# A change to a kernel

A Trainium2 kernel in raw Bass. Each change is traced through the code before it is run; then its result is given, and at the end why.

## The inputs

From the reference program:

~~~python
kernel_name = 'mk_gnn_preln_d4_gnn_r32_cd8cd6'
~~~

The reference program's inputs, by name, type and shape:

~~~text
x: float32 [3125, 128]
src: int32 [100000]
dst: int32 [100000]
edge_attr_16: float32 [100000, 16]
edge_attr_3: float32 [100000, 3]
L0_gnn_W_msg1: float32 [259, 128]
L0_gnn_b_msg1: float32 [128]
L0_gnn_W_msg2: float32 [128, 128]
L0_gnn_b_msg2: float32 [128]
L0_gnn_W_gate: float32 [256, 128]
L0_gnn_b_gate: float32 [128]
L0_gnn_W_upd1: float32 [256, 128]
L0_gnn_b_upd1: float32 [128]
L0_gnn_W_upd2: float32 [128, 128]
L0_gnn_b_upd2: float32 [128]
L0_gnn_ln_gamma: float32 [128]
L0_gnn_ln_beta: float32 [128]
L1_gnn_Ws: float32 [5, 128, 128]
L1_gnn_bs: float32 [5, 128]
L1_gnn_ews: float32 [5, 128, 16]
L1_gnn_ebs: float32 [5, 128]
L2_gnn_W1: float32 [128, 256]
L2_gnn_a1_src: float32 [256]
L2_gnn_a1_dst: float32 [256]
L2_gnn_b1: float32 [256]
L2_gnn_W2: float32 [256, 128]
L2_gnn_a2_src: float32 [128]
L2_gnn_a2_dst: float32 [128]
L2_gnn_b2: float32 [128]
L3_gnn_W: float32 [128, 128]
L3_gnn_att: float32 [4, 64]
~~~

## The kernel

This version passes the check below. Parts that the changes do not touch are left out, as marked.

~~~python
import concourse.bass as bass
from concourse import mybir
from contextlib import ExitStack
N, D, E = 3125, 128, 100000
P = 125
NT = N // P
EP = 128
ET = 4
CE = EP * ET
NC = 196
TILES = NC * ET
WD = 25
NW = N // WD
# ... lines 14 to 16 left out
KEYS = NT * WD
# ... lines 18 to 20 left out
AW = 1 + 16
MW = AW + D
RING = 3
# ... lines 24 to 33 left out
RMAX = bass.bass_isa.ReduceOp.max
# ... lines 35 to 43 left out
def bcast(ap, n, m):
    return ap.unsqueeze(2).broadcast_to([ap.shape[0], n, m])
def prepare(nc, t, a, keep):
    with ExitStack() as ctx:
        sb = lambda n, s, d: ctx.enter_context(nc.sbuf_tensor("A_" + n, s, d))
        pb = lambda n, s, d: ctx.enter_context(nc.psum_tensor("A_" + n, s, d))
# ... lines 50 to 70 left out
        step_id, left = sb("step_id", [EP, STEPS], F32), sb("left", [HP, 2, STEPS], F16)
        ones, one_row, third = sb("ones", [HP, EP], F16), sb("one_row", [P, NT], F32), sb("third", [EP, 2], F32)
# ... lines 73 to 75 left out
        psC = pb("psC", [EP, 512], F32)
        (wloads, wc_in, feat_in, src_in, dst_in, last_in, iotas, chain, var_ready, std_ready, shift_ready, h_ready, hT_ps, hT_ready, pq_ps,
         p_ready, q_based, q_hi, q_rest, q_mid, q_ready, left_ready, cnt_ready, row_ready, row_stored, leave_ready, leave_stored, one_ready,
         stored, tabled, zeroed, feat_hi, feat_rest, feat_mid, feat_lo, feat_stored, wp_ready, pad_stored) = (sem(n) for n in (
            "wloads", "wc_in", "feat_in", "src_in", "dst_in", "last_in", "iotas", "chain", "var_ready", "std_ready", "shift_ready",
            "h_ready", "hT_ps", "hT_ready", "pq_ps", "p_ready", "q_based", "q_hi", "q_rest", "q_mid", "q_ready", "left_ready", "cnt_ready",
# ... lines 82 to 91 left out
        def _(sp):
# ... lines 93 to 101 left out
            for g in range(G):
# ... lines 103 to 105 left out
                sp.wait_ge(p_ready, g + 1)
# ... lines 107 to 112 left out
            for m in range(3):
                sp.dma_start(t["Q"][m, N:N + 3 * WD, :], q_part[m][(G - 1) % 2][0:3 * WD, 0, :]).then_inc(pad_stored, 16)
# ... lines 115 to 122 left out
        def _(pool):
            i = nc.gpsimd.iota
            kw = dict(allow_small_or_imprecise_dtypes=True)
            i(edges_of[:, :], pattern=[[WD, NW - 1]], base=WD, channel_multiplier=0, **kw).then_inc(iotas, 1)
# ... lines 127 to 130 left out
            i(keep["iota_d"][:, :], pattern=[[1, WD]], base=0, channel_multiplier=0, **kw).then_inc(iotas, 1)
# ... lines 132 to 135 left out
        def _(act):
# ... lines 137 to 168 left out
            def p_tiles(g):
# ... lines 170 to 173 left out
                nc.scalar.copy(p_out[g % 2][:, 0:n, :], psP[g % 2][:, 0:n, :]).then_inc(p_ready, 1)
# ... lines 175 to 180 left out
            zero_from = keep["iota_d"][:, 0:1].broadcast_to([EP, N])
# ... lines 182 to 186 left out
            for q in range(2):
                act.dma_start(t["leave"][q * HP:(q + 1) * HP].unsqueeze(1), leave_i[:, q:q + 1]).then_inc(leave_stored, 16)
# ... lines 189 to 191 left out
            act.dma_start(t["row"][0:TILES * EP].rearrange("(p i) -> p i", i=TILES), keep["lo"][:]).then_inc(row_stored, 16)
            act.dma_start(t["row"][TILES * EP:].rearrange("(p i) -> p i", p=2), keep["lo"][0:2, 0:3 * CE // 2]).then_inc(row_stored, 16)
            act.dma_start(dst[:], a["dst_p"]).then_inc(dst_in, 16)
            for g in range(G):
# ... lines 196 to 203 left out
                if g == 0:
                    act.wait_ge(leave_stored, 32)
                    act.dma_start(keep["leave"][:, :], t["leave"].unsqueeze(0)).then_inc(stored, 16)
# ... lines 207 to 218 left out
        def _(pe):
# ... lines 220 to 233 left out
            for g, (i0, n) in enumerate(groups):
# ... lines 235 to 237 left out
                if g >= 2:
                    pe.wait_ge(p_ready, g - 1)
                    pe.wait_ge(q_based, g - 1)
                for q in range(n):
                    c = slice(q * P, (q + 1) * P)
# ... lines 243 to 246 left out
        def _(dve):
# ... lines 248 to 261 left out
            def spread(g):
                i0, n = groups[g]
                c = slice(i0, i0 + n)
# ... lines 265 to 273 left out
            def q_first(g):
                n = groups[g][1]
                dve.wait_ge(pq_ps, g + 1)
                v.tensor_tensor(q_f[:, 0:n, :], psQ[g % 2][:, 0:n, :], b1[:].unsqueeze(1).broadcast_to([P, n, D]), ALU.add).then_inc(q_based, 1)
# ... lines 278 to 286 left out
            def windows(of, scale, shift):
                link(v.tensor_scalar(win[:], of, scale, shift, ALU.mult, ALU.add))
                link(v.tensor_scalar(win[:], win[:], ROUND, None, ALU.add))
                link(v.tensor_scalar(win[:], win[:], -ROUND, None, ALU.add))
            four = lambda x: x.rearrange("p (c t) -> p c t", t=ET)
            key, place = keep["ab"][:, :, 0:ET], keep["ab"][:, :, ET:2 * ET]
            def identities():
                dve.wait_ge(iotas, 5)
                link(v.tensor_copy(keep["ident32"][:], keep["iota_lo"]))
                link(v.tensor_scalar(keep["ident32"][:], keep["ident32"][:], keep["rowid"][:], None, ALU.is_equal))
# ... lines 297 to 311 left out
            def weight_parts():
# ... lines 313 to 317 left out
                for n in range(2):
                    last = v.tensor_scalar(third[:, n:n + 1], keep["rowid"][:], float(WD * (n + 1)), float(-WD), ALU.is_ge, ALU.mult)
# ... lines 320 to 322 left out
            def step_tables():
# ... lines 324 to 326 left out
                link(v.memset(keep["same"][0:WD, :], 0.0))
                link(v.tensor_tensor(keep["same"][0:WD, 1:STEPS], keep["far"][0:WD, 1:STEPS], keep["far"][0:WD, 0:STEPS - 1], ALU.is_equal))
                link(v.tensor_scalar(keep["base"][0:3 * WD, :], keep["far"][0:3 * WD, :], float(WD), float(-HALF_N), ALU.mult, ALU.add))
# ... lines 330 to 335 left out
            def edge_tables():
                dve.wait_ge(dst_in, 32)
                dve.wait_ge(src_in, 16)
                windows(dst[:], 1.0 / WD, -12.0 / WD)
                link(v.scalar_tensor_tensor(out=place, in0=four(win[:]), scalar=float(FAR - WD), in1=four(dst[:]), op0=ALU.mult, op1=ALU.add))
# ... lines 341 to 343 left out
                v.scalar_tensor_tensor(out=key, in0=four(win[:]), scalar=float(WD), in1=place, op0=ALU.mult, op1=ALU.add).then_inc(tabled, 1)
# ... lines 345 to 366 left out
def edge_loop(nc, t, a, keep):
    with ExitStack() as ctx:
        sb = lambda n, s, d: ctx.enter_context(nc.sbuf_tensor("B_" + n, s, d))
        pb = lambda n, s, d: ctx.enter_context(nc.psum_tensor("B_" + n, s, d))
        sem = lambda n: ctx.enter_context(nc.semaphore("B_" + n))
        two = lambda n, s, d: [sb(f"{n}{u}", s, d) for u in range(2)]
        V = 4
        U = 2 * V
        KQ = 3 * WD
        K = KQ + 27
        CT = keep["CT_all"][:, 0:NT * N].rearrange("p (s d) -> p s d", d=N)
        rel = two("rel", [EP, 2 * ET], F32)
        hot_m, hot_lo = two("hot_m", [EP, ET, HOT], F16), two("hot_lo", [EP, ET, EP], F16)
        hot_d = [sb(f"hot_d{u}", [EP, ET, WD], F32) for u in range(V)]
        place, qw = two("place", [KQ, V * CE], F16), two("qw", [K, V, D], BF16)
        hT = [sb(f"hT{u}", [K, CE], BF16) for u in range(V)]
        attr = two("attr", [EP, V, ET, 16], F32)
        pg = sb("pg", [EP, RING, ET, D], F32)
        msg = [sb(f"msg{u}", [EP, ET, MW], F32) for u in range(V)]
        prev, sums = two("prev", [WD, MW], F32), two("sums", [WD, V, MW], F32)
        psE = [pb(f"psE{u}", [EP, ET, D], F32) for u in range(2)]
        psC = [[pb(f"psC{u}{b}", [EP, 512], F32) for b in range(2)] for u in range(2)]
        psG = [pb(f"psG{u}", [WD, 512], F32) for u in range(2)]
        four_in = [sem(f"four_in{u}") for u in range(2)]
        feat_in = [sem(f"feat_in{u}") for u in range(V)]
        sums_stored = [sem(f"sums_stored{u}") for u in range(2)]
        landed = keep["landed"]
        (fixed, primed, rel_ready, hT_ready, hot_ready, q_ps, c_ps, g_ps, pre_ready, relu_done, c_out, g_out, p_ready, attr_used, go) = (sem(n) for n in (
            "fixed", "primed", "rel_ready", "hT_ready", "hot_ready", "q_ps", "c_ps", "g_ps", "pre_ready", "relu_done", "c_out", "g_out", "p_ready", "attr_used", "go"))
        row_v = t["row"].rearrange("(o e) -> o e", o=1)
        feat_v = t["feat"].rearrange("r m f e -> (r m f) e")
        block = ctx.enter_context(nc.Block())
        def window(k, c):
            if isinstance(k, int) and k == 0:
                return 0
            return nc.s_assert_within(k - c, 0, NW - 1, skip_runtime_bounds_check_because="each step before this one left a chunk or a window, so the step less its chunk is its window")
        def ahead(c, c0):
            return nc.s_assert_within(c - c0, 0, V - 1, skip_runtime_bounds_check_because="a step leaves at most one chunk, and the fourth step has three before it")
        def steps(eng, body):
            for u in range(U):
                body(u, u, 0)
            with eng.Fori(1, STEPS // U - 1) as i:
                for u in range(U):
                    body(i * U + u, u, i)
            for u in range(U):
                body(STEPS - U + u, u, STEPS // U - 1)
        def chunk(eng, k):
            return eng.value_load(keep["chunk_of"][0:1, bass.ds(k, 1)], min_val=0, max_val=NC - 1)
        @block.sync
        def _(sp):
            for u in range(2):
                for s in range(V):
                    sp.dma_start(qw[u][KQ:K, s, :], t["wq"]).then_inc(fixed, 16)
            def body(k, u, i):
                f, b = u % V, u // V
                c = chunk(sp, k)
                if f == 0:
                    sp.wait_ge(q_ps, k + V)
                    sp.wait_ge(attr_used, k + V)
                    sp.dma_start(place[b][:], row_v[:, bass.ds(c * CE, V * CE)].broadcast_to([KQ, V * CE])).then_inc(four_in[b], 16)
                    w0 = window(k, c)
                    for m in range(3):
                        q_rows = t["Q"][m, bass.ds(w0 * WD, V * WD), :].rearrange("(w r) n -> r w n", r=WD)
                        sp.dma_start(qw[b][m * WD:(m + 1) * WD, :, :], q_rows).then_inc(four_in[b], 16)
                    sp.dma_start(attr[b][:], a["attr16"][:, bass.ds(c, V), :, :]).then_inc(four_in[b], 16)
                sp.wait_ge(q_ps, k + 5)
                sp.dma_start(hT[f][KQ:K, :], feat_v[:, bass.ds(c * CE, CE)]).then_inc(feat_in[f], 16)
            steps(sp, body)
        @block.gpsimd
        def _(pool):
            for c in range(NC):
                if c >= RING:
                    gone = pool.value_load(keep["leave"][0:1, c - RING:c - RING + 1], min_val=0, max_val=STEPS - 1)
                    pool.wait_ge(pre_ready, gone + 3)
                    pool.sem_inc(go, 1)
                for q in range(ET):
                    nc.gpsimd.indirect_dma_start(
                        out=pg[:, c % RING, q, :], out_offset=None, in_=t["P"],
                        in_offset=bass.IndirectOffsetOnAxis(ap=keep["src"][:, c * ET + q:c * ET + q + 1], axis=0),
                    ).then_inc(landed[c % 2], 16)
                if c:
                    pool.wait_ge(landed[(c - 1) % 2], 16 * ET * ((c - 1) // 2 + 1))
                    pool.sem_inc(p_ready, 1)
            pool.wait_ge(landed[(NC - 1) % 2], 16 * ET * ((NC - 1) // 2 + 1))
            pool.sem_inc(p_ready, 1)
        @block.vector
        def _(dve):
            v = nc.vector
            dve.sem_inc(pre_ready, 2)
            dve.sem_inc(attr_used, 2 * V)
            for u in range(2):
                v.memset(prev[u][:], 0.0)
                v.memset(sums[u][:], 0.0)
            for u in range(V):
# ... lines 461 to 470 stand in the diff
                v.tensor_scalar(rel[b][:], keep["ab"][:, bass.ds(c, 1), :].squeeze(1), keep["far"][:, bass.ds(k, 1)], None, ALU.subtract).then_inc(rel_ready, 1)
                if f == 0:
                    chunks["first"] = c
                    dve.wait_ge(four_in[j], i * 80 + 80)
# ... lines 475 to 505 stand in the diff
        def _(act):
            act.sem_inc(g_out, 1)
            act.sem_inc(c_out, 4)
            for u in range(2):
                act.sem_inc(sums_stored[u], 16)
            act.wait_ge(primed, 1)
            chunks = {}
            def take_sums(k, u, i, c, c0):
                b, f, j = u % 2, u % V, u // V
                at = 0 if f == 0 else ahead(f + c0, c)
                act.wait_ge(g_ps, k + 5)
                nc.scalar.activation(prev[b][:], psG[b][:, 0:MW], ACT.Copy, scale=keep["same"][0:WD, bass.ds(k + 1, 1)])
                nc.scalar.copy(sums[j][:, bass.ds(at, 1), :].squeeze(1), psG[b][:, 0:MW]).then_inc(g_out, 1)
                if f == V - 1:
                    act.wait_ge(g_out, k + 2)
                    act.wait_ge(sums_stored[1 - j], i * 16 + 16 + 16 * j)
                    out_rows = t["S"][bass.ds(window(k - f, c0) * WD, V * WD), :].rearrange("(w r) n -> r w n", r=WD)
                    act.dma_start(out_rows, sums[j][:]).then_inc(sums_stored[j], 16)
            def body(k, u, i):
                b, f = u % 2, u % V
                c = chunks[u] = chunk(act, k)
                w = window(k, c)
                act.wait_ge(pre_ready, k + 3)
                nc.scalar.activation(msg[f][:, :, 17:MW], msg[f][:, :, 17:MW], ACT.Relu).then_inc(relu_done, 1)
                if u:
                    take_sums(k - 1, u - 1, i, chunks[u - 1], chunks[(u - 1) // V * V])
                elif not (isinstance(k, int) and k == 0):
                    take_sums(k - 1, U - 1, i - 1, chunk(act, k - 1), chunk(act, k - V))
                for s in range(2):
                    act.wait_ge(c_ps, k * 2 + s + 5)
                    s0, n = s * HALF[0], HALF[s]
                    nc.scalar.copy(CT[:, s0:s0 + n, bass.ds(w * WD, WD)], psC[b][s][:, 0:n * WD].rearrange("p (s d) -> p s d", d=WD)).then_inc(c_out, 1)
            steps(act, body)
            take_sums(STEPS - 1, U - 1, STEPS // U - 1, chunks[U - 1], chunks[V])
            for u in range(2):
                act.wait_ge(sums_stored[u], 16 * (STEPS // U) + 16)
        @block.tensor
        def _(pe):
            pe.sem_inc(q_ps, 2 * V)
            pe.sem_inc(c_ps, 4)
            pe.sem_inc(g_ps, 4)
            pe.wait_ge(fixed, 32 * V)
            pe.wait_ge(primed, 1)
            chunks = {}
            def query(k, u):
                b, f, j = u % 2, u % V, u // V
                c = chunks[u] = chunk(pe, k)
                if f == 0:
                    chunks["first"] = c
                at = 0 if f == 0 else ahead(f + chunks["first"], c)
                pe.wait_ge(hT_ready, k + 1)
                pe.wait_ge(pre_ready, k + 1)
                for q in range(ET):
                    last = nc.tensor.matmul(psE[b][:, q, :], hT[f][:, q * EP:(q + 1) * EP], qw[j][:, bass.ds(at, 1), :].squeeze(1), start=True, stop=True)
                last.then_inc(q_ps, 1)
            def counts(k, u):
                b = u % 2
                pe.wait_ge(hot_ready, k + 1)
                for s in range(2):
                    s0, n = s * HALF[0], HALF[s]
                    pe.wait_ge(c_out, k * 2 + s + 1)
                    for q in range(ET):
                        nc.tensor.matmul(psC[b][s][:, 0:n * WD], hot_lo[b][:, q, :], hot_m[b][:, q, s0 * WD:(s0 + n) * WD], start=q == 0, stop=False)
            def carry(k, u):
                b = u % 2
                w = window(k, chunks[u])
                for s in range(2):
                    s0, n = s * HALF[0], HALF[s]
                    pe.wait_ge(c_out, k * 2 + s + 3)
                    nc.tensor.matmul(psC[b][s][:, 0:n * WD], keep["ident16"][:], CT[:, s0:s0 + n, bass.ds(w * WD, WD)], start=False, stop=True).then_inc(c_ps, 1)
            def sum_up(k, u):
                b, f = u % 2, u % V
                pe.wait_ge(relu_done, k + 1)
                pe.wait_ge(g_out, k + 1)
                for q in range(ET):
                    nc.tensor.matmul(psG[b][:, 0:MW], hot_d[f][:, q, :], msg[f][:, q, :], start=q == 0, stop=False)
                nc.tensor.matmul(psG[b][:, 0:MW], keep["ident32"][0:WD, 0:WD], prev[1 - b][:], start=False, stop=True).then_inc(g_ps, 1)
            query(0, 0)
            def body(k, u, i):
                if u == 0 and not (isinstance(k, int) and k == 0):
                    chunks[0] = chunks["first"] = chunk(pe, k)
                counts(k, u)
                if not (isinstance(k, int) and k == STEPS - 1):
                    query(k + 1, (u + 1) % U)
                if not (isinstance(k, int) and k == 0):
                    sum_up(k - 1, (u + U - 1) % U)
                carry(k, u)
            steps(pe, body)
            sum_up(STEPS - 1, U - 1)
def node_update(nc, t, a, keep):
    with ExitStack() as ctx:
        sb = lambda n, s, d: ctx.enter_context(nc.sbuf_tensor("C_" + n, s, d))
        pb = lambda n, s, d: ctx.enter_context(nc.psum_tensor("C_" + n, s, d))
# ... lines 599 to 614 left out
        s, sT, eT = two("s", [P, 4, MW], F32), sb("sT", [D, GC], F32), two("eT", [AW, GC], F32)
# ... lines 616 to 618 left out
        psX = pb("psX", [AW, 512], F32)
        psO = [pb(f"psO{u}", [P, 4, D], F32) for u in range(2)]
        (loads, wT_ps, wT_out, w_ps, w_out, turned, hT_out, u_ps, g_ps, up_out, gate_out, v_ps, new_ready, back_ps, shift1, normed1,
         x_based, x_ready, shift2, h_ready, chain, diag, sT_out, eT_out, x_in, x_stored, var1, std1, var2, std2) = (sem(n) for n in (
            "loads", "wT_ps", "wT_out", "w_ps", "w_out", "turned", "hT_out", "u_ps", "g_ps", "up_out", "gate_out", "v_ps", "new_ready",
# ... lines 624 to 632 left out
        def _(sp):
# ... lines 634 to 637 left out
                sp.dma_start(s[g % 2][:, 0:groups[g][1], :], tiles(t["S"][0:N, :], g)).then_inc(s_in[g % 2], 16)
            for g in range(2):
                load(g)
            for o_, v in ((bg[:], a["b_gate"].unsqueeze(1)), (bu1[:], a["b_upd1"].unsqueeze(1)), (bu2[:], a["b_upd2"].unsqueeze(1)),
# ... lines 642 to 644 left out
            for g in range(G + 2):
                if g + 2 < G:
                    load(g + 2)
                if g < G:
                    i0, w = groups[g][0] * P, groups[g][1] * P
                    sp.wait_ge(eT_out, g + 1)
                    sp.dma_start(t["ext"][0:AW, i0:i0 + w], eT[g % 2][:, 0:w]).then_inc(ext_stored[g % 2], 16)
# ... lines 652 to 664 left out
        def _(pool):
# ... lines 666 to 671 left out
            for g in range(G):
                n = groups[g][1]
                nc.gpsimd.tensor_tensor(x[g][:, 0:n, :], x[g][:, 0:n, :], beta[:].unsqueeze(1).broadcast_to([P, n, D]), ALU.add).then_inc(x_based, 1)
            pool.wait_ge(diag, 1)
        @block.tensor
        def _(pe):
# ... lines 678 to 682 left out
            def turn(g):
# ... lines 684 to 691 left out
                for q in range(groups[g][1]):
                    c = slice(q * P, (q + 1) * P)
                    nc.tensor.transpose(psH[:, c], h[g % 2][:, q, :], keep["ident32"][0:P, 0:P])
                    nc.tensor.transpose(psS[:, c], s[g % 2][:, q, AW:MW], keep["ident32"][0:P, 0:P])
                    last = nc.tensor.transpose(psX[:, c], s[g % 2][:, q, 0:AW], keep["ident32"][0:P, 0:P])
                last.then_inc(turned, 1)
            def products(g):
# ... lines 699 to 702 left out
                for ps, k, out, done in ((psU, 1, up_out, u_ps), (psG, 0, gate_out, g_ps)):
# ... lines 704 to 732 left out
        def _(act):
            for o_, v in ((wm2[:], a["W_msg2"]), (bm2[:], a["b_msg2"].unsqueeze(1)), (wu2[:], a["W_upd2"])):
# ... lines 735 to 738 left out
            def take(g):
# ... lines 740 to 743 left out
                if g >= 2:
                    act.wait_ge(g_ps, g - 1)
# ... lines 746 to 774 left out
            for g in range(G + 2):
                take(g + 1)
                if g < G:
# ... lines 778 to 782 left out
                    act.wait_ge(g_ps, g + 1)
# ... lines 784 to 791 left out
        def _(dve):
# ... lines 793 to 799 left out
            def moments(g, k, of, ready):
                i0, n = groups[g]
                for q in range(n):
                    last = v.bn_stats(stats[:, k, q, :], of[:, q, :])
# ... lines 804 to 808 left out
            def spread(g, k, done, ready):
                if 0 <= g < G:
                    i0, n = groups[g]
                    c = slice(i0, i0 + n)
# ... lines 813 to 819 left out
            def second(g):
# ... lines 821 to 825 left out
                link(v.tensor_tensor(og, og, gamma[:].unsqueeze(1).broadcast_to([P, n, D]), ALU.mult))
# ... lines 827 to 830 left out
            def take(g):
                if g < G:
                    w = groups[g][1] * P
                    dve.wait_ge(turned, g + 1)
                    if g:
                        dve.wait_ge(g_ps, g)
                    v.tensor_copy(sT[:, 0:w], psS[:, 0:w]).then_inc(sT_out, 1)
            take(0)
            for g in range(G + 2):
                take(g + 1)
                if g < G:
                    w = groups[g][1] * P
                    c = slice(0, w)
# ... lines 844 to 854 left out
def sage(nc, t, a, keep):
    with ExitStack() as ctx:
        sb = lambda n, s, d: ctx.enter_context(nc.sbuf_tensor("D_" + n, s, d))
        pb = lambda n, s, d: ctx.enter_context(nc.psum_tensor("D_" + n, s, d))
        sem = lambda n: ctx.enter_context(nc.semaphore("D_" + n))
        L, NB, XB = 5, 3, 3
# ... lines 861 to 880 left out
        (loads, ew_ps, ewT_out, ewW_ps, ewW_out, va_ps, va_out, ext_in, z_ready, sums, turned, hT_ready, g_ps, p0, rest_ready, p1,
         parts_ready, x_ready, var_ready, sd_ready, norm_ready, h_ready, consts, chain) = (sem(n) for n in (
            "loads", "ew_ps", "ewT_out", "ewW_ps", "ewW_out", "va_ps", "va_out", "ext_in", "z_ready", "sums", "turned", "hT_ready", "g_ps",
# ... lines 884 to 912 left out
        def _(pe):
            def turn(n):
                if n < NT:
                    pe.wait_ge(h_in[n // 5], 16)
                    of = ha[:, n, 1:D + 1]
                elif n < M:
                    pe.wait_ge(z_ready, n - NT + 1)
                    of = z[:, (n - NT) % NB, :]
                else:
                    pe.wait_ge(h_ready, n - M + 1)
                    of = ha[:, n - M, 1:D + 1]
                if n >= 2:
                    pe.wait_ge(hT_ready, n - 1)
                nc.tensor.transpose(psT[n % 2][:, 0:P], of, keep["ident32"][:]).then_inc(turned, 1)
            def product(n):
                l, j = n // NT, n % NT
                pe.wait_ge(hT_ready, n + 1)
                if n >= M:
# ... lines 931 to 934 left out
                    nc.tensor.matmul(psG[n % 2][:, 0:2], hT[:, n % 2, :], va[:], start=True, stop=True).then_inc(g_ps, 1)
# ... lines 936 to 938 left out
                nc.tensor.matmul(psG[n % 2][:, 0:D], hT[:, n % 2, :], W[:, l, :], start=True, stop=True).then_inc(g_ps, 1)
# ... lines 940 to 988 left out
        def _(act):
            act.dma_start(ew[0:1, :, :], a["ebs"].unsqueeze(0)).then_inc(loads, 16)
            act.dma_start(ew[1:17, :, :], a["ewsT"].rearrange("l f n -> f l n")).then_inc(loads, 16)
            act.dma_start(ew[17:18, :, :], a["ebs"].unsqueeze(0)).then_inc(loads, 16)
            act.dma_start(W[:], a["Ws"].rearrange("l p n -> p l n")).then_inc(loads, 16)
            act.dma_start(b, a["bs"].rearrange("l n -> (l n)").unsqueeze(0)).then_inc(loads, 16)
# ... lines 995 to 998 left out
            def turned_out(n):
                act.wait_ge(turned, n + 1)
                if n >= 2:
                    act.wait_ge(g_ps, n - 1)
                nc.scalar.activation(hT[:, n % 2, :], psT[n % 2][:, 0:P], ACT.Relu).then_inc(hT_ready, 1)
            def split(n):
                l, j = n // NT, n % NT
                turned_out(n)
                act.wait_ge(g_ps, n + 1)
# ... lines 1008 to 1027 left out
        def _(dve):
# ... lines 1029 to 1068 left out
            def maxima(j):
                dve.wait_ge(g_ps, M + j + 1)
# ... lines 1071 to 1100 left out
def attend(nc, t, a, keep, name, second):
    with ExitStack() as ctx:
        sb = lambda n, s, d: ctx.enter_context(nc.sbuf_tensor(f"{name}_{n}", s, d))
        pb = lambda n, s, d: ctx.enter_context(nc.psum_tensor(f"{name}_{n}", s, d))
# ... lines 1105 to 1149 left out
        def due(g, k, step):
            at = g - NT - k
            c, at = at // NT, at % NT
            return c * CB + at // step if at >= 0 and 0 <= c < NCH and at % step == 0 and at // step < CB else None
# ... lines 1154 to 1159 left out
        def _(pool):
            if second:
# ... lines 1162 to 1165 left out
                for c in range(NCH):
                    xc = x[:, c * CB:(c + 1) * CB, :]
                    nc.gpsimd.tensor_tensor(xc, xc, b2[:].unsqueeze(1).broadcast_to([P, CB, D]), ALU.add).then_inc(x_based, 1)
# ... lines 1169 to 1176 left out
        def _(sp):
            if second:
# ... lines 1179 to 1183 left out
                for k in range(2):
                    for g in range(HEADS):
                        sp.dma_start(att[g * HC:(g + 1) * HC, k * HEADS + g:k * HEADS + g + 1], a["att"][g, k * HC:(k + 1) * HC].unsqueeze(1)).then_inc(loads, 16)
            else:
# ... lines 1188 to 1190 left out
                sp.dma_start(av[:, 0:1], a["a2_src"].unsqueeze(1)).then_inc(loads, 16)
                sp.dma_start(av[:, 1:2], a["a2_dst"].unsqueeze(1)).then_inc(loads, 16)
                for k in range(2):
                    sp.dma_start(b1[:, k:k + 1], a["b1"][k * D:(k + 1) * D].unsqueeze(1)).then_inc(loads, 16)
# ... lines 1195 to 1212 left out
        def _(dve):
# ... lines 1214 to 1220 left out
            if second:
# ... lines 1222 to 1229 left out
                with dve.Fori(0, NT) as s:
                    step = Serial(dve, chain, base + s)
                    step(v.scalar_tensor_tensor(out=acc, in0=CT[:, bass.ds(s * N, N)], scalar=pos[:, bass.ds(s, 1)],
# ... lines 1233 to 1277 left out
            def renew(n):
                c, j = n // CB, n % CB
                k, at = place(j)
# ... lines 1281 to 1283 left out
                v.scalar_tensor_tensor(out=x[:, n, :], in0=psO[c % 2][k][:, at + 1:at + DA], scalar=rz[:, c % 2, j:j + 1], in1=x[:, n, :], op0=ALU.mult, op1=ALU.add).then_inc(x_new, 1)
# ... lines 1285 to 1315 left out
        def _(act):
# ... lines 1317 to 1321 left out
            def divide(n):
                c, j = n // CB, n % CB
                k, at = place(j)
# ... lines 1325 to 1328 left out
                nc.scalar.activation(o[:, n % 2, :], psO[c % 2][k][:, at + 1:at + DA], ACT.Copy, scale=rz[:, c % 2, j:j + 1]).then_inc(o_ready, 1)
# ... lines 1330 to 1376 left out
        def _(pe):
# ... lines 1378 to 1398 left out
            def sums(g):
# ... lines 1400 to 1408 left out
                for j in range(CB):
                    k, at = place(j)
                    last = nc.tensor.matmul(psO[c % 2][k][:, at:at + DA], w[g % SLOTS][:, j * P:(j + 1) * P], ha[:, s, 0:DA], start=False, stop=s == NT - 1 and j in (2, 4))
# ... lines 1412 to 1445 left out
def top_attention(nc, t, a, keep, out):
    with ExitStack() as ctx:
        sb = lambda n, s, d: ctx.enter_context(nc.sbuf_tensor("F3_" + n, s, d))
        pb = lambda n, s, d: ctx.enter_context(nc.psum_tensor("F3_" + n, s, d))
# ... lines 1450 to 1459 left out
        row = sb("row", [EP, N], F32)
# ... lines 1461 to 1471 left out
        index = sb("index", [EP, NT * TOP], I32)
        got = [sb(f"got{u}", [EP, W8, RW], F32) for u in range(2)]
# ... lines 1474 to 1487 left out
        def _(sp):
# ... lines 1489 to 1491 left out
            def load_row(h):
                if h:
                    sp.wait_ge(signs, 2 * NT * h)
                sp.dma_start(row[:], t["aj"][h * N:(h + 1) * N].partition_broadcast(EP)).then_inc(row_in, 16)
# ... lines 1496 to 1516 left out
        def _(pool):
            for T in range(TILES_ALL):
# ... lines 1519 to 1522 left out
                for i in range(TOP):
                    nc.gpsimd.indirect_dma_start(
                        out=got[G % 2][:, (T % GT) * TOP + i, :], out_offset=None, in_=t["tab"],
                        in_offset=bass.IndirectOffsetOnAxis(ap=index[:, u * TOP + i:u * TOP + i + 1], axis=0),
# ... lines 1527 to 1542 left out
        def _(act):
            act.wait_ge(turned, 1)
            nc.scalar.copy(ajT[:], psA[:]).then_inc(aj_out, 1)
            def sign(h, j):
                at = h * NT + j
                if j == 0:
                    act.wait_ge(row_in, 16 * (h + 1))
                for k, c, n in ((0, 0, JW), (1, JW, N - JW)):
                    if at + k:
                        act.wait_ge(signs, 2 * at + k)
                    nc.scalar.activation(junk[:, 0:n], row[0:P, c:c + n], ACT.Sign, bias=keep["aj"][:, h, j:j + 1], scale=-1.0,
                                         accum_out=rho[:, k, at:at + 1]).then_inc(signs, 1)
# ... lines 1555 to 1573 left out
        def _(dve):
# ... lines 1575 to 1581 left out
            def make_ready(s):
                for c0 in range(0, N, SW):
                    n = min(SW, N - c0)
                    c = CT[:, s * N + c0:s * N + c0 + n]
                    v.tensor_scalar(scratch[:, 0:n], c, 0.0, ABSENT, ALU.is_equal, ALU.mult)
# ... lines 1587 to 1603 left out
            def weigh(G):
                g, grp = divmod(G, NG)
                s = slice(grp * W8, (grp + 1) * W8)
# ... lines 1607 to 1613 left out
                for q in range(GT):
                    c = slice(q * TOP, (q + 1) * TOP)
# ... lines 1616 to 1620 left out
                ai = keep["ai_flat"][:, G * GT:(G + 1) * GT].unsqueeze(2).broadcast_to([P, GT, TOP])
                link(v.tensor_tensor(three(z[:]), three(got_[0:P, :, HC]), ai, ALU.add))
                link(v.scalar_tensor_tensor(out=r[:], in0=z[:], scalar=0.2, in1=z[:], op0=ALU.mult, op1=ALU.max))
                link(v.tensor_tensor(three(e[:]), three(r[:]), three(r[:])[:, :, 0:1].broadcast_to([P, GT, TOP]), ALU.subtract))
                v.tensor_scalar(e[:], e[:], 0.0, None, ALU.min).then_inc(z_ready, 1)
            def mix(G):
# ... lines 1627 to 1631 left out
                link(v.tensor_tensor(three(e[:]), three(e[:]), den[:, 1, :].unsqueeze(2).broadcast_to([P, GT, TOP]), ALU.mult))
                link(v.tensor_tensor(got_[0:P, :, 0:HC], got_[0:P, :, 0:HC], e[:].unsqueeze(2).broadcast_to([P, W8, HC]), ALU.mult))
# ... lines 1634 to 1648 left out
            for T in range(TILES_ALL):
                g, u = divmod(T, NT)
                s = slice(u * TOP, (u + 1) * TOP)
# ... lines 1652 to 1675 left out
def program(nc, a, out):
    dram = lambda n, s, d: nc.dram_tensor(n, s, d, kind="Internal").ap()
    t = {
        "P": dram("P_rows", (N, D), F32), "Q": dram("Q_parts", (3, N + 3 * WD, D), BF16), "wq": dram("feature_weights", (27, D), BF16),
        "x": dram("x_rows", (N, D), F32), "h": dram("h_rows", (N, D), F32), "b12": dram("target_bounds", (2 * NT, P), F32),
        "ext": dram("edge_sums", (EXT, N), F32), "tab": dram("head_rows", (HEADS * N, RW), F32),
        "S": dram("target_sums", (N + 3 * WD, MW), F32), "row": dram("edge_targets", ((NC + 3) * CE,), F16), "feat": dram("feature_parts", (3, 3, 3, TILES * EP), BF16), "leave": dram("chunk_leaves", (NC,), I32), "aj": dram("a_j", (HEADS * N,), F32),
    }
    with ExitStack() as ctx:
        sb = lambda n, s, d: ctx.enter_context(nc.sbuf_tensor(n, s, d))
        keep = {
            "ident32": sb("ident32", [EP, EP], F32), "ident16": sb("ident16", [EP, EP], F16),
            "CT_all": sb("counts_T", [EP, NT * N + 1], F16),
# ... lines 1689 to 1691 left out
        with ExitStack() as early:
            se = lambda n, s, d: early.enter_context(nc.sbuf_tensor(n, s, d))
            keep.update({
                "iota_key": se("iota_key", [EP, HOT], F16), "iota_d": se("iota_d", [EP, WD], F32),
                "rowid": se("rowid", [EP, 1], F32),
                "rowmod": se("rowmod", [EP, 1], F32), "base": se("base", [EP, STEPS], F32), "far": se("far", [EP, STEPS], F32), "same": se("same", [EP, STEPS + 1], F32), "ab": se("ab", [EP, NC, 2 * ET], F32),
                "lo": se("lo", [EP, TILES], F16), "src": se("src", [EP, TILES], I32),
            })
            keep["iota_lo"] = keep["iota_key"][:, 0:EP]
# ... lines 1701 to 1708 left out
        with ExitStack() as mid:
            keep["ha"] = mid.enter_context(nc.sbuf_tensor("ha", [P, NT, D + 3], F32))
# ... lines 1711 to 1724 left out
def kernel(**inputs):
# ... lines 1726 to 1735 left out
    def padded(v, fill):
        return _np.concatenate([v, _np.full((TILES * EP - E,) + v.shape[1:], fill, v.dtype)])
    for name, short in _NAMES.items():
# ... lines 1739 to 1744 left out
        if short in ("src_p", "dst_p"):
            v = v.reshape(TILES, EP).T
        if short == "attr3":
            v = padded(v, 0).T
        if short == "attr16":
            v = _np.concatenate([padded(v, 0), _np.zeros((3 * CE, 16), v.dtype)]).reshape(NC + 3, ET, EP, 16).transpose(2, 0, 1, 3)
# ... lines 1751 to 1759 left out
~~~

## The check

Each version is built for the chip and then run in the instruction-level simulator with its race detector on. The run must end, and the outputs must be finite and agree with the reference within bounds. A version can fail by a data race, a semaphore race, a deadlock, NaN or inf, wrong values, a read of memory that it has not written, or a refusal by the build. The simulator fills memory that was never written with NaN and refuses most reads of bytes that still belong to an earlier tile.

## Change 1, to the kernel above

~~~diff
--- before.py
+++ after.py
@@ -461,10 +461,12 @@
                 last = v.memset(msg[u][:, :, 0:1], 1.0)
             last.then_inc(primed, 1)
             chunks = {}
-            def targets(b, f, half):
-                q = slice(half * ET // 2, (half + 1) * ET // 2)
-                v.tensor_tensor(hot_d[f][:, q, :], keep["iota_d"][:].unsqueeze(1).broadcast_to([EP, ET // 2, WD]),
-                                rel[b][:, ET:2 * ET][:, q].unsqueeze(2).broadcast_to([EP, ET // 2, WD]), ALU.is_equal)
+            def add(k, u, i):
+                b, f = u % 2, u % V
+                c = chunks[u]
+                dve.wait_ge(p_ready, c + 1)
+                dve.wait_ge(q_ps, k + 2 * V + 1)
+                v.tensor_tensor(msg[f][:, :, 17:MW], psE[b][:], pg[:, bass.ds(c % RING, 1), :, :].squeeze(1), ALU.add).then_inc(pre_ready, 1)
             def prepare_step(k, u, i):
                 b, f, j = u % 2, u % V, u // V
                 c = chunks[u] = chunk(dve, k)
@@ -475,31 +477,25 @@
                 at = 0 if f == 0 else ahead(c, chunks["first"])
                 dve.wait_ge(feat_in[f], i * 32 + j * 16 + 16)
                 v.tensor_scalar(hT[f][0:KQ, :], place[j][:, bass.ds(at * CE, CE)], keep["base"][0:KQ, bass.ds(k, 1)], keep["rowmod"][0:KQ, :], ALU.subtract, ALU.is_equal).then_inc(hT_ready, 1)
-                dve.wait_ge(rel_ready, k + 1)
-                dve.wait_ge(g_ps, k + 1)
-                targets(b, f, 0)
                 v.tensor_tensor(hot_lo[b][:], keep["iota_lo"].unsqueeze(1).broadcast_to([EP, ET, EP]),
                                 keep["lo"][:, bass.ds(c * ET, ET)].unsqueeze(2).broadcast_to([EP, ET, EP]), ALU.is_equal)
-                targets(b, f, 1)
+                if not (isinstance(k, int) and k == 0):
+                    add(k - 1, (u + U - 1) % U, i)
+                dve.wait_ge(rel_ready, k + 1)
                 for q in range(ET):
                     last = v.tensor_scalar(hot_m[b][:, q, :], keep["iota_key"][:], rel[b][:, q:q + 1], None, ALU.is_equal)
-                    if q == 1:
-                        of = attr[j][:, bass.ds(at, 1), :, :].squeeze(1)
-                        v.tensor_tensor(msg[f][:, :, 1:AW], of, of, ALU.max).then_inc(attr_used, 1)
-                last.then_inc(hot_ready, 1)
-            def add(k, u, i):
-                b, f = u % 2, u % V
-                c = chunks[u]
-                dve.wait_ge(p_ready, c + 1)
-                dve.wait_ge(q_ps, k + 2 * V + 1)
-                v.tensor_tensor(msg[f][:, :, 17:MW], psE[b][:], pg[:, bass.ds(c % RING, 1), :, :].squeeze(1), ALU.add).then_inc(pre_ready, 1)
+                dve.wait_ge(g_ps, k + 1)
+                v.tensor_tensor(hot_d[f][:], keep["iota_d"][:].unsqueeze(1).broadcast_to([EP, ET, WD]),
+                                rel[b][:, ET:2 * ET].unsqueeze(2).broadcast_to([EP, ET, WD]), ALU.is_equal).then_inc(hot_ready, 1)
+                v.tensor_copy(msg[f][:, :, 1:AW], attr[j][:, bass.ds(at, 1), :, :].squeeze(1)).then_inc(attr_used, 1)
             prepare_step(0, 0, 0)
             def body(k, u, i):
                 last = isinstance(k, int) and k == STEPS - 1
                 if u == 0 and not (isinstance(k, int) and k == 0):
                     chunks[0] = chunks["first"] = chunk(dve, k)
-                add(k, u, i)
-                if not last:
+                if last:
+                    add(k, u, i)
+                else:
                     prepare_step(k + 1, (u + 1) % U, i + (u + 1) // U)
             steps(dve, body)
         @block.scalar
~~~

### Trace

1. The diff, hunk by hunk, all on the vector queue of `edge_loop`.
   - `targets` goes. `add` moves above `prepare_step` with its text unchanged; it touches `p_ready`, `q_ps`, `psE[b]`, `pg`, `msg[f]` columns 17 to MW, `pre_ready`.
   - The `rel_ready` and `g_ps` waits move from before the first half of `hot_d` to later points.
   - `hot_lo[b]` is now written straight after `hT[f]`, and `add(k - 1, ...)` follows it.
   - `hot_m[b]` follows the `rel_ready` wait; the `g_ps` wait then precedes one whole `hot_d[f]` write, which now raises `hot_ready`.
   - The attribute move into `msg[f][:, :, 1:AW]` becomes a `tensor_copy` after `hot_d`, raising `attr_used`.
   - `body` calls `add` only at the last step; otherwise `prepare_step(k + 1)` contains it.

2. Names and indices in the moved `add`. `prepare_step(k+1, (u+1)%U)` calls `add(k, u)` through `(u + U - 1) % U`. For u=0 inside the Fori, `chunks[0]` is reloaded by `body` before use. For u=7, `prepare_step` sets `chunks[0]` and `add` reads `chunks[7]`, which was set one body earlier in the same trip. `prepare_step(0, 0, 0)` skips `add`. At the last step k = STEPS-1, `add` uses `chunks[7]`. There are STEPS adds in all, one per step, in order. Closed.

3. Operand legality. `hot_d[f][:]` is [128, 4, 25], and both inputs broadcast to the same shape, with partitions from dim 0. The `tensor_copy` moves [128, 4, 16] of F32 from SBUF to SBUF. No PSUM or dtype rule is touched. Closed.

4. Does `hot_ready` still cover everything `counts` reads? `pe.wait_ge(hot_ready, k + 1)` precedes reads of `hot_lo[b]` and `hot_m[b]`. Both writes precede `hot_d` on the vector queue, and the Trainium skill gives that engine strict FIFO issue and states that the next op does not start until the pipeline empties, though it warns that this is not a visibility fence for a same-engine reader. Here the reader is another engine waiting on a later instruction's completion increment. Nothing is lost on this side.

5. Is the attribute copy seen by `sum_up`? It now comes after `hot_ready`. `sum_up(k)` waits `relu_done` k+1; ACT's Relu waits `pre_ready` k+3, which with the preset 2 means `add(k)` has finished. `add(k)` sits in `prepare_step(k+1)`, later on the vector queue than the copy of step k. Write-after-read: the copy follows `dve.wait_ge(g_ps, k + 1)`; with preset 4 this means sum_ups 0 to k-4 are done, and k-4 is the previous user of `msg[f]` and `hot_d[f]`. For k=4 the wait is 5, so `sum_up(0)` is done. The write of columns 17 to MW by `add(k-1)` is behind the `g_ps` wait of `prepare_step(k-1)`, value k, so `sum_up(k-5)` is done, the previous user of that slot. Closed.

6. `attr_used`. The preset is 8. SP at f == 0 waits k+4, so at k=8 it needs 12, four copies, steps 0 to 3, the previous users of `attr[0]`. Same count as before. Closed.

7. Deadlock? `add(k-1)` waits `q_ps` k+8, so queries 0 to k-1 are complete. `query(k-1)` needs `hT_ready` k and `pre_ready` k, that is `add(k-3)`. Ahead of it on the tensor queue, `counts(k-2)` needs `hot_ready` k-1, from `prepare_step(k-2)`, and `c_out` from step k-4. All are earlier vector work or ACT work fed by earlier adds. The `g_ps` wait needs `sum_up(k-4)`, fed by `add(k-4)`. The pool's `pre_ready` wait needs `add(gone)` for a chunk three back. No cycle appears.

8. What frees `hot_lo[b]` for rewriting? There are two buffers, so step k overwrites what `counts(k-2)` reads as the stationary operand. In the old order `add(k-1)` ran before `prepare_step(k)`, and its line `dve.wait_ge(q_ps, k + 2 * V + 1)`, with k-1 in place of k, demands k+8, hence `query(k-1)` complete. On the tensor queue `body(k-2)` issues `counts(k-2)` and then `query(k-1)`, and the Trainium skill's TensorE page states that MATMULs start and complete in program order. So the old wait covered `counts(k-2)`.

9. In the new order, `hot_lo[b]` is written before that wait. Is there another one? By hand at k=2, b=0:
   - `prepare_step(0)` raises `hot_ready` to 1.
   - `prepare_step(1)` writes `hot_lo[1]`; its `add(0)` waits `q_ps` 9, preset 8, so only `query(0)` is complete. `query(0, 0)` is issued before `body(0)`, so before `counts(0)`. Its `g_ps` wait is 2, met by the preset 4.
   - `prepare_step(2)` writes `rel[0]`, waits `feat_in[2]` for 16, writes `hT[2]`, then writes `hot_lo[0]`.
   - The `feat_in[2]` DMA is behind SP's `q_ps` wait 2+5 = 7, met by the preset. `p_ready` comes from the pool's gathers, independent of `counts(0)`.
   
   So nothing makes `counts(0)`, which reads `hot_lo[0]`, finish before the vector engine writes step 2's values.

10. A middle trip, k=20: the last `q_ps` wait passed before `hot_lo[0]` is `add(18)`, value 27, so queries 0 to 18. `query(18)` is issued in `body(17)`, before `counts(18)`. The `g_ps` wait of `prepare_step(19)` is 20, so `sum_up(15)`, issued in `body(16)`. At k=20, f=0: `four_in` is behind `q_ps` 24, queries 0 to 15, and `attr_used`, raised by the vector engine itself; `feat_in` is behind 25, queries 0 to 16. None reaches `counts(18)`. The last steps are the same. The semaphores in the other direction, `hot_ready` to `counts`, order only write before read.

11. `hot_m[b]` is written after `add(k-1)`, so after `query(k-1)` and `counts(k-2)`; it stays protected. `psE[b]` is guarded both ways by `q_ps` and `pre_ready` unchanged. `rel[b]` is read only on the vector queue, behind the `rel_ready` wait.

12. Weighing. The one fault is the early `hot_lo[b]` write: a tensor-engine read of `hot_lo` in `counts(k-2)` and a vector write at step k, unordered from step 2 onwards. Wrong counts would follow only if the write truly overtakes the read; the missing order itself is present on every schedule, which the race detector is expected to report first. The forecast is a data race on `hot_lo`.

Verdict before the run: it fails with a data race (chance of passing: 5 in 100).

### Result

The version failed with a data race.

~~~text
RaceCondition: Single-core race (core 0)
WRITE(B_hot_lo0) without proper synchronization with prior op READ(B_hot_lo0) which is PE instruction #86, but this WRITE is only synchronized with PE instructions through #81.
Prior Instruction I-9396 :  PE Matmult wait:S[B_c_out]>=2 out=[dt.float32@B_psC01_set:[[512, 128], [1, 300]]] in=[dt.float16@B_hot_m0_set+325:[[2504, 128], [1, 300]], dt.float16@B_hot_lo0_set:[[512, 128], [1, 128]]] start_tensor_calc=True stop_tensor_calc=False tile_size=(128, 128) tile_position=(0, 0) 
Current Instruction I-6720 : DVE TensorTensor out=[dt.float16@B_hot_lo0_set:[[512, 128], [1, 512]]] in=[dt.float16@iota_key_set:[[626, 128], [0, 4], [1, 128]], dt.float16@lo_set:R[DVE_tmp_6725][[784, 128], [1, 4], [0, 128]]] op=AluOpType.is_equal 
~~~

## Trying a fix

Step 9 found this: the write I-6720 to `B_hot_lo0` is step 2's, and the read I-9396, PE #86, is in `counts(0)`, half s = 1 (`c_out` >= 2, `psC01`). PE ordering reaches only #81. Moving the write behind `add(k - 1)` restores step 8's wait.

~~~diff
--- before.py
+++ after.py
@@ -478,8 +478,8 @@
                 dve.wait_ge(feat_in[f], i * 32 + j * 16 + 16)
                 v.tensor_scalar(hT[f][0:KQ, :], place[j][:, bass.ds(at * CE, CE)], keep["base"][0:KQ, bass.ds(k, 1)], keep["rowmod"][0:KQ, :], ALU.subtract, ALU.is_equal).then_inc(hT_ready, 1)
+                if not (isinstance(k, int) and k == 0):
+                    add(k - 1, (u + U - 1) % U, i)
                 v.tensor_tensor(hot_lo[b][:], keep["iota_lo"].unsqueeze(1).broadcast_to([EP, ET, EP]),
                                 keep["lo"][:, bass.ds(c * ET, ET)].unsqueeze(2).broadcast_to([EP, ET, EP]), ALU.is_equal)
-                if not (isinstance(k, int) and k == 0):
-                    add(k - 1, (u + U - 1) % U, i)
                 dve.wait_ge(rel_ready, k + 1)
                 for q in range(ET):
~~~

Before step k writes `hot_lo[b]`, `add(k - 1)` now waits for `q_ps` k+8, so `query(k - 1)` and, ahead of it on the tensor queue, `counts(k - 2)` are complete. `query(k - 1)` needs nothing from step k's `hot_lo`, so no cycle arises. No count or buffer changes. The remaining risk is a second fault hidden by this one, in the moved `g_ps` wait or the later attribute copy; both recount cleanly. Chance of passing: 91 in 100.

The patched version passed the check.

The pass confirms that placing the `hot_lo[b]` write behind `add(k - 1)` closes this race in the simulator; the patched version was not run on a chip. The patch cures the fault and keeps the rest of the change. It gives up the early `hot_lo[b]` write, which now also stands behind the `p_ready` wait that this buffer does not need. `hot_m[b]` already followed `add(k - 1)`, so it needs no mending.

## Why change 1 failed

The rule is that a buffer read on another queue may be rewritten only once waits, taken together with queue order, place the write after its last read. The `q_ps` wait, written to guard `psE`, supplied that by way of the tensor queue: `body(k-2)` issues `counts(k-2)` before `query(k-1)`, and matmuls complete in program order, as step 8 states.

A chip is exposed too: no wait there orders the write behind the read either. How often values would change there was not measured.

The trace in hindsight. The forecast before the first run was right. Steps 8 to 10 decided it, and their recounts hold: 9 against preset 8 gives `query(0)`, and 27 gives queries 0 to 18.

Step 4 leaves out the limit on its phrase "the next op does not start until the pipeline empties": the same skill page adds that a next op that is not held starts earlier. Its conclusion does not need the phrase, since `hot_ready` is raised by an instruction later on the same strict FIFO queue.

Since the patched version passed with the same waits and counts, `attr_used` and the absence of deadlock in steps 6 and 7 are settled for the simulator. The pass does not test the `g_ps` count of step 5 alone: the `q_ps` wait in `add(k-1)` reaches `query(k-1)`, and the tensor queue issues `sum_up(k-4)` before it. That count holds by the printed lines. The verdict did not rest on left-out lines, but step 2's count of adds uses the value of `STEPS` and step 7's remark on the pool uses the contents of `keep["leave"]`, and both are set in left-out lines.

To carry over. When a block holding a wait is moved later on a queue, recheck every read and write that now precedes it: that wait may have been the only thing freeing a reused buffer, here through the reader's program order, although its semaphore serves another purpose.
